# A change to a kernel

A Trainium2 kernel in raw Bass. Each change is traced through the code before it is run; then its result is given, and at the end why.

## The inputs

From the reference program:

~~~python
kernel_name = 'mk_seq_preln_d1_jaxref_r4_5c19c4'
~~~

The reference program's inputs, by name, type and shape:

~~~text
L0_attn_x: float32 [16, 512, 512]
L0_attn_Wq: float32 [256, 512]
L0_attn_Wk: float32 [256, 512]
L0_attn_Wv: float32 [512, 512]
L0_attn_Wog: float32 [512, 512]
L0_attn_Wig: float32 [8, 512]
L0_attn_big: float32 [8]
L0_attn_Wfg: float32 [8, 512]
L0_attn_bfg: float32 [8]
L0_attn_gamma: float32 [8, 64]
L0_attn_Wout: float32 [512, 512]
L0_ffn_w1: float32 [2048, 512]
L0_ffn_b1: float32 [2048]
L0_ffn_w2: float32 [512, 2048]
L0_ffn_b2: float32 [512]
~~~

## The kernel

This version passes the check below. Parts that the changes do not touch are left out, as marked.

~~~python
from contextlib import ExitStack
import concourse.bass as bass
from concourse import mybir
F32 = mybir.dt.float32
F16 = mybir.dt.float16
I32 = mybir.dt.int32
ALU = mybir.AluOpType
ACT = mybir.ActivationFunctionType
AX = mybir.AxisListType
P = 128
CAP = 15.0
MLSTM_EPS = 1e-6
# ... lines 13 to 28 left out
DVE_L, DVE_A = 3, 6 + 2 + 4 * 5 + 4 + 2
POOL_A = 4
def block_program(nc, x, Wq, Wk, Wv, Wog, Wig, big, Wfg, bfg, gamma, Wout, w1, b1, w2, b2, out):
    B, S, D = x.shape
    QK, DV_ALL = Wq.shape[0], Wv.shape[0]
    NH, DHV = gamma.shape
    DQ = QK // NH
    FF = w1.shape[0]
    T = S // P
    KD = D // P
    NF = FF // P
    HG = NH * DQ // P
    H4 = NH // HG
    VA = DHV + 1
    GATE_F = 32
    GROWS = GATE_F + NH
    ROW_C, ROW_EM, ROW_G = range(3)
    STACK = 2 * 32 + NH
    UNITS = FF * D // (P * D)
# ... lines 48 to 68 left out
    with ExitStack() as ctx:
# ... lines 70 to 73 left out
        def sem(name):
            return ctx.enter_context(nc.semaphore(name))
        wT = sb("wT", [P, 2, KD, 4 * D], F16)
        wgT = sb("wgT", [P, KD, 2, P // 2], F16)
        w1T = sb("w1T", [P, KD, FF], F16)
        w2T = sb("w2T", [P, NF, D], F16)
# ... lines 80 to 83 left out
        ident16 = sb("ident16", [P, P], F16)
        causal = sb("causal", [P, P])
        one = sb("one", [P, 1])
# ... lines 87 to 119 left out
        asums, thr, nthr = (w12[:, i, :] for i in (0, 2, 3))
        scratch = cst[:, :, :, :].rearrange("p c g n -> p (c g n)")
        ones, peaks, peak_col = scratch[:, 0:P], scratch[:, P:P + 7], scratch[:, P + 8:P + 9]
# ... lines 123 to 133 left out
        rows = gT[:, :, :, :].bitcast(F32).rearrange("p a n s -> p (a n s)").rearrange("p (n s) -> p n s", s=D)
        pa, pf = pb("pa"), pb("pf")
        psh = ctx.enter_context(nc.psum_tensor("psh", [P, H4, 512], F32))
        ps, ph = psh[:, 0:2, :], psh[:, 2:4, :]
        peak_rows, peak_all, totals = ph[:, 0, 0:P], ph[:, 1, 0:7], pf[:, 0, 0:2]
        s_wload = [sem(f"s_wload{g}") for g in range(5)]
        s_bias, s_small = sem("s_bias"), sem("s_small")
        s_w12 = [[sem(f"s_w{w}load{n}") for n in range(4)] for w in (1, 2)]
# ... lines 142 to 156 left out
        s_wfree = [sem(f"s_wfree{n}") for n in range(6)]
        s_abs = sem("s_abs")
# ... lines 159 to 170 stand in the diff
        res_loaded, res_last = sem("res_loaded"), sem("res_last")
        r_stored, w_stored = sem("r_stored"), sem("w_stored")
# ... lines 173 to 175 left out
        pa_fill, pf_fill, ps_fill, ph_fill = sem("pa_fill"), sem("pf_fill"), sem("ps_fill"), sem("ph_fill")
        pa_free = [sem("pa_free0"), sem("pa_free1")]
        pf_free = [sem("pf_free0"), sem("pf_free1")]
# ... lines 179 to 214 left out
        def pa_done(b, use):
            return pa_taken(b, use) + 1
        def x_index(b, k):
            return k if b == 0 else KD + X_PAIRS[k // 2] + k
        def ps_done(b, n):
            return at(b, PS_USES[n % 2], PS_USES[n % 2] - HG + n // H4 + 1)
        def in_ps(n):
            return n % H4 < 2
        def score_use(n):
            return U_S + 2 * (n // H4) + n % 2
# ... lines 225 to 232 stand in the diff
            return at(fb, PF_USES, pf_index(fb, use) + 1)
        def pf_taken(fb, use):
            return at(fb, PF, PF_SETUP + pf_index(fb, use) // 2)
        def pf_done(fb, use):
            return at(fb, PF, PF_SETUP + pf_index(fb, use) // 2 + 1)
        def tok(t):
            return slice(t * P, (t + 1) * P)
        HALVES = (slice(0, T // 2), slice(T // 2, T))
        RES_TILES = (slice(0, T // 2), slice(T // 2, T - 1), slice(T - 1, T))
# ... lines 242 to 250 left out
        USES_V, USE_GATE, USES_QK, USES_O, USES_OUT = range(4), 4, range(5, 9), range(9, 13), range(13, 17)
# ... lines 252 to 263 left out
                    x2T[:, :, :, :, :].bitcast(F32).rearrange("p a t k c -> p (a t k c)").rearrange("p (t d) -> p t d", d=D))[n]
        def tern(u):
# ... lines 266 to 273 stand in the diff
        block = ctx.enter_context(nc.Block())
        @block.sync
        def _(sp):
            sp.dma_start(xin[:, :, :], x[0].rearrange("(t p) d -> p t d", p=P)).then_inc(x_loaded, 16)
            for g, parts in enumerate(((Wv,), (Wq, Wk), (Wog,), (Wout,))):
                n = 0
                for w in parts:
                    k = w.shape[0] // P
                    sp.dma_start(group_rows(g)[:, n:n + k, :], w.rearrange("(n p) d -> p n d", p=P)).then_inc(s_wload[g], 16)
                    n += k
                if g == G_V:
                    sp.wait_ge(s_const, 1)
                    sp.dma_start(th[0:NH, :], Wig).then_inc(s_wload[4], 16)
                    sp.dma_start(th[GATE_F:GROWS, :], Wfg).then_inc(s_wload[4], 16)
                    sp.dma_start(gate_bias[0:NH, :], big.unsqueeze(1)).then_inc(s_bias, 16)
                    sp.dma_start(gate_bias[GATE_F:GROWS, :], bfg.unsqueeze(1)).then_inc(s_bias, 16)
# ... lines 290 to 294 left out
            for n in range(4):
                if n == 3:
                    load_w1(sp, G_OUT)
                sp.dma_start(early_w2(n), w2.rearrange("(n p) (c d) -> p n c d", p=P, d=D)[:, n, :, :]).then_inc(s_w2early[n], 16)
            def residual(b, tiles):
                if isinstance(b, int) and b == 0:
                    sp.wait_ge(ps_fill, PS_FILLS)
                    sp.wait_ge(pa_fill, pa_filled(b, score_use(NH - 1)))
                else:
                    sp.wait_ge(part2_ok, at(b - 1, 2, 2))
                sp.dma_start(xres[:, tiles, :], x[b].rearrange("(t p) d -> p t d", p=P)[:, tiles, :]
                             ).then_inc(res_last if tiles == RES_TILES[2] else res_loaded, 16)
            def gate_rows(b):
                sp.wait_ge(r_ok, at(b, 1, 1))
                sp.dma_start(gate_r[b], th[0:NH, :]).then_inc(r_stored, 16)
                sp.wait_ge(gate_act, at(b, 5, 4))
                sp.dma_start(gate_w[b], ge[:, 0:LATE]).then_inc(w_stored, 16)
# ... lines 312 to 317 stand in the diff
                                 .rearrange("p (h s) -> p h s", s=S)).then_inc(r_loaded[g], 16)
                sp.wait_ge(w_stored, at(b, 16, 16))
                for h in range(H4):
                    for g in range(HG):
                        sp.dma_start(qw[h * DQ:(h + 1) * DQ, g, :],
                                     gate_w[b, g * H4 + h, :].partition_broadcast(DQ)).then_inc(w_loaded, 16)
            def load_x(b):
                if b < B:
                    sp.dma_start(xin[:, :, :], x[b].rearrange("(t p) d -> p t d", p=P)).then_inc(x_loaded, 16)
# ... lines 327 to 330 left out
            def transpose_x(b):
                sp.wait_ge(part1_ok, at(b, 1, -1))
                load_x(b + 1)
                sp.wait_ge(pa_fill, pa_filled(b - 1, U_O + KD - 1))
                residual(b - 1, RES_TILES[1])
                sp.dma_start(xT[:, :, :, :, :].rearrange("p a t k c -> p (a t k) c"),
                             parts1.rearrange("p a t d -> p (a t d)"), transpose=True).then_inc(xT_loaded, 16)
            def store(fb, t, wait=True):
                if wait:
                    result_ready(fb, t)
                sp.dma_start(out[fb, tok(t), :], x1b[:, t, :]).then_inc(out_stored[t], 16)
# ... lines 342 to 352 stand in the diff
                    if j == T - 1:
                        residual(b, RES_TILES[2])
                    elif fb is not None:
                        store(fb, j, wait=False)
                    sp.dma_start(hoT[:, j, :, :, :].rearrange("p a k c -> p (a k) c"),
                                 head_parts[j % 2].rearrange("p a d -> p (a d)"),
                                 transpose=True).then_inc(hoT_loaded[j], 16)
                if fb is not None:
                    store(fb, T - 1)
# ... lines 362 to 374 stand in the diff
                transpose_x(b + 1)
                heads_out(b, b - 1)
            gate_rows(B - 1)
            transpose_x2(B - 2)
            residual(B - 1, RES_TILES[1])
# ... lines 380 to 382 left out
            for t in range(T):
                sp.wait_ge(out_stored[t], 16 * B)
        @block.gpsimd
        def _(pool):
# ... lines 387 to 400 left out
            nc.gpsimd.affine_select(out=causal[:, :], in_=causal[:, :], compare_op=ALU.is_ge, fill=MASKED,
                                    base=0, pattern=[[1, P]], channel_multiplier=-1).then_inc(s_pchain, 1)
            pool.wait_ge(s_pchain, 2)
            nc.gpsimd.tensor_copy(ident16[:, :], ident[:, :]).then_inc(s_ident, 1)
# ... lines 405 to 417 stand in the diff
                        pool.wait_ge(r_loaded[n // 2], at(b, 16, 16))
                    rows_of = dec[:, 2 * n:2 * n + 2, :].rearrange("p h (t s) -> p (h t) s", s=P)
                    nc.gpsimd.tensor_tensor(rows_of, rows_of,
                                            causal[:, :].unsqueeze(1).to_broadcast([P, 2 * T, P]),
                                            ALU.add).then_inc(masked, 1)
            def weigh_queries(b):
                pool.wait_ge(fcol_ok, at(b, 1, 1))
                pool.wait_ge(pa_free[(U_Q + 1) % 2], pa_done(b, U_Q + 1))
                pool.wait_ge(pa_free[U_Q % 2], pa_done(b, U_Q))
# ... lines 427 to 437 left out
            def residual_bias(b, t):
                use = U_Y + t
                pool.wait_ge(pa_free[use % 2], pa_done(b, use))
# ... lines 441 to 453 left out
            def sequence(b, ahead):
                first = isinstance(b, int) and b == 0
# ... lines 456 to 463 stand in the diff
                    gated_lo(b, j - 1)
                    head_norm(b, j)
                gated_lo(b, T - 1)
                for t in range(T):
                    if t == 1 and b + 2 < B:
# ... lines 469 to 476 left out
        def _(act):
# ... lines 478 to 492 left out
            def weights_hi(*uses):
# ... lines 494 to 511 left out
            def absolute_sums2(*quarters):
                for n in quarters:
                    act.wait_ge(s_w2early[n], 16)
                    nc.scalar.activation(early_w2(n), early_w2(n), ACT.Abs, accum_out=asum2[:, n:n + 1]).then_inc(s_abs, 1)
                    sums.next()
            def absolute_sums1(*pairs):
                for n in pairs:
                    act.wait_ge(s_w12[0][n // 2], 16)
                    act.wait_ge(s_abs, sums.n)
                    act.wait_ge(gate_act, 5)
# ... lines 522 to 547 stand in the diff
                    n = x_index(b, k)
                    act.wait_ge(pa_fill, n + 1)
                    nc.scalar.activation(xT[:, HI, :, k, :], by_tile(pa[:, n % 2, :]), ACT.Copy, scale=X_SCALE).then_inc(x_hi, 1)
# ... lines 551 to 557 stand in the diff
            def tokens2_hi(fb, half):
                act.wait_ge(xn2_ok, at(fb, T, half.stop))
                nc.scalar.activation(parts2[:, HI, half, :], xres[:, half, :], ACT.Copy, scale=X_SCALE).then_inc(part2_hi, 1)
            def gates(b, fb):
                def weights_between(*uses):
                    if isinstance(b, int) and b == 0:
                        weights_hi(*uses)
                def sums_between(n):
                    if isinstance(b, int) and b == 0:
# ... lines 567 to 577 stand in the diff
                act.wait_ge(gate_dve, at(b, 4, 2))
# ... lines 579 to 613 left out
            def sigmoids(b):
                for n in (U_O + 2, U_O + 3):
                    act.wait_ge(pa_free[n % 2], pa_done(b, n))
                nc.scalar.activation(sig[:, :, :], sig[:, :, :], ACT.Sigmoid).then_inc(sig_ok, 1)
# ... lines 618 to 627 left out
            def queries(b, *ns):
                if 0 in ns:
                    act.wait_ge(r_stored, at(b, 16, 16))
                    act.wait_ge(w_stored, at(b, 16, 16))
                for n in ns:
                    use = U_Q + n
                    act.wait_ge(pa_fill, pa_filled(b, use))
                    nc.scalar.activation(qT[:, n, :], pa[:, use % 2, :], ACT.Copy,
                                         scale=evac[:, W_GELU:W_GELU + 1]).then_inc(pa_free[use % 2], 1)
            def decay(b, first):
# ... lines 638 to 640 left out
                for h in (first, first + 1):
                    for j in range(T):
                        last = nc.scalar.activation(dec[:, h, tok(j)], dec[:, h, tok(j)], ACT.Exp,
                                                    bias=gtok[:, j, ROW_C, h:h + 1])
# ... lines 645 to 662 left out
            def squares(b, j):
                act.wait_ge(ph_free, at(b, PH_USES, U_H + j + 1))
                nc.scalar.activation(square, cent[j % 2].rearrange("p (a s) -> p a s", a=2), ACT.Square).then_inc(sq_ok, 1)
            def gated_hi(b, j):
                act.wait_ge(gated_ok, at(b, T, j + 1))
                if j >= 2:
                    act.wait_ge(hoT_loaded[j - 2], at(b, 16, 16))
                nc.scalar.activation(head_parts[j % 2][:, HI, :], cent[j % 2], ACT.Copy).then_inc(ho_hi, 1)
            def sequence(b, fb, ahead):
                run_f = fb is not None
# ... lines 673 to 675 left out
                if run_f:
                    keys(b, 1)
                    gate_columns(b)
# ... lines 679 to 699 stand in the diff
                output_gate(b, 1)
                decay(b, 4)
                decay(b, 6)
                output_gate(b, 2, 3)
# ... lines 704 to 744 stand in the diff
            split_hi(0, range(KD))
            weights_hi(*USES_V)
            weights_hi(USE_GATE)
            replace_rows(G_V)
            absolute_sums2(0)
# ... lines 750 to 754 left out
            act.wait_ge(gs_ok, at(B - 1, NF, 0))
# ... lines 756 to 758 left out
        def _(dve):
# ... lines 760 to 813 left out
            def weights_lo(*uses):
                for n in uses:
# ... lines 816 to 825 left out
                    nc.vector.scalar_tensor_tensor(lo, src, scale, hi, ALU.mult, ALU.subtract).then_inc(s_wfree[w_bank(n)], 1)
            def thresholds():
                dve.wait_ge(s_abs, 4 + UNITS // 2)
                nc.vector.tensor_reduce(asums[:, 0:1], asum1[:, :], AX.X, ALU.add)
                nc.vector.tensor_reduce(asums[:, 1:2], asum2[:, :], AX.X, ALU.add).then_inc(s_asum, 1)
                dve.wait_ge(s_allsum, 1)
# ... lines 832 to 860 stand in the diff
                nc.vector.tensor_tensor(dev[:, :], stats[:, :, 2], stats[:, :, 5], ALU.add).then_inc(order, 1)
# ... lines 862 to 878 left out
            def norm_apply(b):
                dve.wait_ge(rstd1_ok, at(b, 1, 1))
                for t in range(T):
                    nc.vector.tensor_scalar(xin[:, t, :], xin[:, t, :], mean[:, t:t + 1], rstd[:, t:t + 1],
                                            ALU.subtract, ALU.mult).then_inc(xn_ok, 1)
            def split_lo(b, ks):
                for k in ks:
                    n = x_index(b, k)
                    dve.wait_ge(x_hi, b * KD + k + 1)
                    nc.vector.scalar_tensor_tensor(xT[:, LO, :, k, :], by_tile(pa[:, n % 2, :]), X_SCALE, xT[:, HI, :, k, :],
                                                   ALU.mult, ALU.subtract).then_inc(pa_free[n % 2], 1)
# ... lines 890 to 1009 left out
            def gated(b, j):
                dve.wait_ge(hn_ok, at(b, T, j + 1))
                if j == 0:
                    dve.wait_ge(sig_ok, at(b, 1, 1))
                    dve.wait_ge(qw_ok, at(b, 1, 1))
                nc.vector.scalar_tensor_tensor(cent[j % 2], cent[j % 2], H_SCALE, sig[:, j, :],
                                               ALU.mult, ALU.mult).then_inc(gated_ok, 1)
# ... lines 1017 to 1049 left out
            def result(fb, t):
                use = U_F2 + t
                dve.wait_ge(pf_fill, pf_filled(fb, use))
                dve.wait_ge(x1b_ok, at(fb, T, t + 1))
                nc.vector.scalar_tensor_tensor(x1b[:, t, :], pf[:, use % 2, :], winv[:, W_GELU:W_GELU + 1], x1b[:, t, :],
                                               ALU.mult, ALU.add).then_inc(pf_free[use % 2], 1)
            def sequence(b, fb, ahead):
                ca = Chain(b, DVE_A)
                run_f = fb is not None
# ... lines 1059 to 1067 left out
                if not run_f:
                    weights_lo(*USES_O[2:4])
                split_parts(b, ca, U_K, kT[:, :, :], k_halves)
                split_parts(b, ca, U_Q, qT[:, :, :], q_halves)
                keys_first(b)
                keys_last(b)
# ... lines 1074 to 1080 stand in the diff
                            gelu_lo(fb, f, b if ahead else None)
                if run_f:
                    if ahead:
# ... lines 1084 to 1146 stand in the diff
            bounds(EARLY, 1)
            split_lo(0, (0, 1))
            scales(EARLY, 1)
            split_lo(0, (2, 3))
            weights_lo(*USES_V)
# ... lines 1152 to 1165 left out
        def _(pe):
            PARTS = ((HI, HI), (HI, LO), (LO, HI))
            def weights(*uses):
                for n in uses:
# ... lines 1170 to 1179 left out
                    for i in range(4):
                        if g is not None:
                            last = nc.tensor.transpose(bank[:, tok(i)], group_rows(g)[:, i, tok(k)], ident[:, :])
                        else:
                            last = nc.tensor.transpose(bank[:, i * GROWS:(i + 1) * GROWS], th[:, tok(i)],
                                                       ident[0:GROWS, 0:GROWS])
                    last.then_inc(s_wfill, 1)
            def maxima(sums, peak_count, step):
                pe.wait_ge(s_sums, sums)
                if peak_count:
                    pe.wait_ge(s_peak, peak_count)
                known = PEAK_COLS[step - 1]
                n = known.stop - known.start
                nc.tensor.transpose(peak_rows[0:n, :], peak[:, known], ident[:, :]).then_inc(s_rows, 1)
                pe.wait_ge(s_rowmax, step)
                nc.tensor.matmul(peak_all[:, 0:n], ones[0:n, :], peaks[0:n, 0:n], start=True, stop=True).then_inc(s_allmax, 1)
            def weight_sums():
                pe.wait_ge(s_asum, 1)
                nc.tensor.matmul(totals, ones, asums, start=True, stop=True).then_inc(s_allsum, 1)
# ... lines 1199 to 1222 stand in the diff
                    pe.wait_ge(pa_free[use % 2], count)
                return pa[:, use % 2, :]
            def take_pf(fb, use):
                pe.wait_ge(pf_free[use % 2], pf_taken(fb, use))
                return pf[:, use % 2, :]
# ... lines 1228 to 1230 left out
            def transposes(b, ks):
                for k in ks:
                    n = x_index(b, k)
                    bank = pa[:, n % 2, :]
                    if n >= 2:
                        pe.wait_ge(pa_free[n % 2], n // 2)
                    for t in range(T):
                        if k == 0:
                            pe.wait_ge(xn_ok, at(b, T, t + 1))
                        last = nc.tensor.transpose(bank[:, tok(t)], xin[:, t, tok(k)], ident[:, :])
                    last.then_inc(pa_fill, 1)
# ... lines 1242 to 1247 left out
            def gates(b):
                bank = take_pa(b, U_GATE)
                for k in range(KD):
                    for part in (HI, LO):
                        last = nc.tensor.matmul(bank, wgT[:, k, :, :].rearrange("p a r -> p (a r)"), xT[:, part, :, k, :],
                                                start=(k == 0 and part == HI), stop=(k == KD - 1 and part == LO))
                last.then_inc(pa_fill, 1)
            def features(b, use, col):
                bank = take_pa(b, use)
                for k in range(KD):
                    for n, (ws, xs) in enumerate(PARTS):
                        last = nc.tensor.matmul(bank, wT[:, ws, k, col:col + P], xT[:, xs, :, k, :],
# ... lines 1260 to 1353 left out
            def project(b, t):
                pe.wait_ge(hoT_loaded[t], at(b, 16, 16))
                tokens(b, U_Y + t, hoT[:, t, :, :, :], C_OUT)
            def transposes2(fb, ks):
                for k in ks:
                    bank = take_pf(fb, U_T2 + k)
                    for t in range(T):
                        if k == 0:
                            pe.wait_ge(xn2_ok, at(fb, T, t + 1))
                        last = nc.tensor.transpose(bank[:, tok(t)], xres[:, t, tok(k)], ident[:, :])
                    last.then_inc(pf_fill, 1)
            def up(fb, f):
                bank = take_pf(fb, U_F1 + f)
                for k in range(KD):
# ... lines 1368 to 1371 left out
                    for part in (HI, LO):
                        last = nc.tensor.matmul(bank, w1T[:, k, tok(f)], x2T[:, part, :, k, :],
                                                start=(k == 0 and part == HI), stop=(k == KD - 1 and part == LO))
                last.then_inc(pf_fill, 1)
            def down(fb, t, fs, b=None, j=None):
# ... lines 1377 to 1379 left out
                for f in fs:
                    if t == 0 and (f % 4 == 0 or f >= NF - 4):
                        pe.wait_ge(gs_ok, at(fb, NF, max(f + 1, min(f + 4, NF - 4))))
                    for part in (HI, LO):
                        last = nc.tensor.matmul(bank, gT[:, part, f, tok(t)], w2T[:, f, :],
# ... lines 1385 to 1391 left out
            def sequence(b, fb, ahead):
                def hidden(*fs):
                    if fb is not None:
                        for f in fs:
                            up(fb, f)
                def model(t, *quarters):
                    if fb is not None:
                        for q in quarters:
                            down(fb, t, QUARTERS[q])
                def chunk(j, t, q):
                    if fb is not None:
                        down(fb, t, QUARTERS[q], b, j)
                    else:
                        chunk_state(b, j)
                        for h in range(NH):
                            chunk_head(b, j, h)
                first = fb is None
                def prepare(*uses):
                    if first:
                        weights(*uses)
# ... lines 1412 to 1417 stand in the diff
                for t in range(T):
                    if t == 0:
                        tokens(b, U_V, xT[:, :, t, :, :], C_V)
                    else:
# ... lines 1422 to 1429 stand in the diff
                    weights_ready(*USES_QK)
                for n in range(HG):
                    features(b, U_K + n, C_QK + QK + n * P)
                    prepare(USES_O[n + 2])
# ... lines 1434 to 1436 left out
                if first:
                    weights_ready(*USES_O)
# ... lines 1439 to 1500 stand in the diff
            transposes(0, (0, 1))
            maxima(2, 0, 1)
            transposes(0, (2, 3))
            weights(USE_GATE)
# ... lines 1505 to 1530 left out
~~~

## The check

Each version is built for the chip and then run in the instruction-level simulator with its race detector on. The run must end, and the outputs must be finite and agree with the reference within bounds. A version can fail by a data race, a semaphore race, a deadlock, NaN or inf, wrong values, a read of memory that it has not written, or a refusal by the build. The simulator fills memory that was never written with NaN and refuses most reads of bytes that still belong to an earlier tile. The race detector takes semaphore waits and drains, with what follows from them, as order. Queue order serves between TensorE's matmuls and transposes, except in the row-tile case below; on another engine it does not order a compute instruction's write after an earlier compute instruction's read, whatever the distance. It also counts as data races, when nothing orders them, two engines on one PSUM bank and 32-partition quadrant, reads included; two matmuls from different row tiles of one tiling mode into one bank and quadrant; and two Pool instructions in which different Q7 cores both read or both write the same 16 partitions, the cores being counted from each operand's start partition. A wait on an engine's compute instruction covers its earlier compute instructions. Most reads of SBUF or PSUM bytes last written under another tensor's name are refused, padding included.

## Change 1, to the kernel above

~~~diff
--- before.py
+++ after.py
@@ -159,12 +159,10 @@
         s_asum = sem("s_asum")
         s_allsum = sem("s_allsum")
         s_thr = sem("s_thr")
-        s_low = [sem("s_low_pool"), sem("s_low_dve")]
+        s_low = sem("s_low")
         s_tern = sem("s_tern")
         s_ufill = sem("s_ufill")
         s_sign = sem("s_sign")
-        s_low2, s_tern2 = sem("s_low2"), sem("s_tern2")
-        s_ufill2 = sem("s_ufill2")
         xT_loaded, x2T_loaded = sem("xT_loaded"), sem("x2T_loaded")
         hoT_loaded = [sem(f"hoT_loaded{t}") for t in range(T)]
         x_loaded = sem("x_loaded")
@@ -225,8 +223,8 @@
         def score_bank(n):
             return ps[:, n % 2, :] if in_ps(n) else pa[:, score_use(n) % 2, :]
         PF = PF_USES // 2
-        PF_W1, PF_W2 = UNITS // 4, UNITS // 2
-        PF_SETUP = PF_W1 + PF_W2
+        PAIRS = UNITS // 2
+        PF_SETUP = 2 * PAIRS
         def pf_index(fb, use):
             return use + (KD if isinstance(fb, int) and fb == B - 1 else 0)
         def pf_filled(fb, use):
@@ -266,8 +264,8 @@
             return x2T[:, HI, u % 4, :, :].rearrange("p k c -> p (k c)")
         def low(u):
             return x2T[:, LO, u % 4, :, :].rearrange("p k c -> p (k c)")
-        def pair_bank(q):
-            return pf[:, q % 2, :].bitcast(F16).rearrange("p (u k c) -> p u k c", u=2, c=P)
+        def matrix(p):
+            return divmod(p, PAIRS)
         def load_w1(engine, n):
             engine.dma_start(rows[:, 4 * n:4 * n + 4, :],
                              w1.rearrange("(n p) d -> p n d", p=P)[:, 4 * n:4 * n + 4, :]).then_inc(s_w12[0][n], 16)
@@ -312,6 +310,8 @@
                 if not (isinstance(b, int) and b == 0):
                     sp.wait_ge(ph_fill, at(b, PH_USES, 0))
                 sp.wait_ge(r_stored, at(b, 16, 16))
+                if b == 0:
+                    sp.wait_ge(s_abs, 2)
                 for g in range(HG):
                     sp.dma_start(dec[:, g * H4:(g + 1) * H4, :],
                                  gate_r[b, g * H4:(g + 1) * H4, :].rearrange("h s -> (h s)").partition_broadcast(P)
@@ -342,11 +342,10 @@
             def result_ready(fb, t):
                 use = U_F2 + t
                 sp.wait_ge(pf_free[use % 2], pf_done(fb, use))
-            def heads_out(b, fb, transposed=None, load=None):
+            def heads_out(b, fb, *between):
                 for j in range(T):
-                    if load is not None and j == T - 2:
-                        transposed()
-                        load()
+                    if between:
+                        between[j]()
                     if fb is not None and j < T - 1:
                         result_ready(fb, j)
                     sp.wait_ge(ho_lo[j], at(b, 1, 1))
@@ -362,13 +361,21 @@
             sp.wait_ge(pa_fill, x_index(0, KD - 1) + 1)
             load_x(1)
             gate_rows(0)
-            for n in range(4):
-                sp.wait_ge(s_tern, 4 * (n + 1))
+            def second_weights(n):
+                sp.wait_ge(s_sign, 2 * n + 2)
+                sp.wait_ge(s_tern, 2 * n + 2)
                 sp.dma_start(rows[:, 4 * n:4 * n + 4, :],
                              w2.rearrange("(n p) (c d) -> p n c d", p=P, d=D)[:, n, :, :]).then_inc(s_w12[1][n], 16)
-            residual(0, RES_TILES[0])
-            residual(0, RES_TILES[1])
-            heads_out(0, None, lambda: sp.wait_ge(pa_fill, x_index(1, KD - 1) + 1), lambda: load_x(2))
+            def second_sequence():
+                second_weights(3)
+                sp.wait_ge(pa_fill, x_index(1, KD - 1) + 1)
+                load_x(2)
+            def first_residuals():
+                second_weights(0)
+                residual(0, RES_TILES[0])
+                residual(0, RES_TILES[1])
+                second_weights(1)
+            heads_out(0, None, first_residuals, lambda: second_weights(2), second_sequence, lambda: None)
             for b in range(1, B - 1):
                 gate_rows(b)
                 transpose_x2(b - 1)
@@ -405,13 +412,6 @@
             def layer_norm(b):
                 pool.wait_ge(var1, at(b, 1, 1))
                 nc.gpsimd.tensor_tensor(rstd[:, :], ve[:, :], half[:, 0:T], ALU.pow).then_inc(rstd1_ok, 1)
-            def ternary_low():
-                for u in range(0, UNITS, 2):
-                    if u == 0:
-                        pool.wait_ge(s_thr, 1)
-                    if u >= 4:
-                        pool.wait_ge(s_tern, u - 3)
-                    nc.gpsimd.tensor_scalar(low(u), rows[:, u, :], nthr[:, 0:1], None, ALU.is_le).then_inc(s_low[0], 1)
             def decay(b):
                 for n in range(NH // 2):
                     if n % 2 == 0:
@@ -456,8 +456,6 @@
                 if first:
                     layer_norm(b + 1)
                 decay(b)
-                if first:
-                    ternary_low()
                 weigh_queries(b)
                 head_norm(b, 0)
                 for j in range(1, T):
@@ -522,26 +520,26 @@
                     nc.scalar.activation(g32[:, :, :], rows[:, 2 * n:2 * n + 2, :], ACT.Abs,
                                          accum_out=asum1[:, n:n + 1]).then_inc(s_abs, 1)
                     sums.next()
+            def signs(*pairs):
+                for p in pairs:
+                    m, q = matrix(p)
+                    act.wait_ge(s_w12[m][q // 2], 16)
+                    if p == 0:
+                        act.wait_ge(s_thr, 1)
+                    if p >= 2:
+                        act.wait_ge(s_ufill, p - 1)
+                    nc.scalar.activation(tern(2 * q), rows[:, 2 * q, :], ACT.Sign, bias=nthr[:, m:m + 1])
+                    nc.scalar.activation(low(2 * q), rows[:, 2 * q, :], ACT.Sign, bias=thr[:, m:m + 1]).then_inc(s_sign, 1)
             def ternary_out(*pairs):
-                for q in pairs:
-                    act.wait_ge(s_ufill, q + 1)
-                    nc.scalar.activation(w1T[:, :, 2 * q * P:(2 * q + 2) * P].rearrange("p k (u c) -> p u k c", c=P),
-                                         pair_bank(q), ACT.Copy).then_inc(pf_free[q % 2], 1)
-            def signs(*pairs):
-                for q in pairs:
-                    act.wait_ge(s_w12[1][q // 2], 16)
-                    if q < 2:
-                        act.wait_ge(s_ufill, UNITS // 2)
-                    else:
-                        act.wait_ge(s_ufill2, q - 1)
-                    nc.scalar.activation(tern(2 * q), rows[:, 2 * q, :], ACT.Sign, bias=nthr[:, 1:2])
-                    nc.scalar.activation(low(2 * q), rows[:, 2 * q, :], ACT.Sign, bias=thr[:, 1:2]).then_inc(s_sign, 1)
-            def ternary2_out(*pairs):
-                for q in pairs:
-                    act.wait_ge(s_ufill2, q + 1)
+                for p in pairs:
+                    m, q = matrix(p)
+                    act.wait_ge(s_ufill, p + 1)
                     for u in (2 * q, 2 * q + 1):
-                        nc.scalar.activation(w2T[:, 4 * (u % 4):4 * (u % 4) + 4, tok(u // 4)],
-                                             pf[:, u % 2, :].rearrange("p (k c) -> p k c", c=P),
+                        if m == 0:
+                            place = w1T[:, :, tok(u)]
+                        else:
+                            place = w2T[:, 4 * (u % 4):4 * (u % 4) + 4, tok(u // 4)]
+                        nc.scalar.activation(place, pf[:, u % 2, :].rearrange("p (k c) -> p k c", c=P),
                                              ACT.Sign).then_inc(pf_free[u % 2], 1)
             def split_hi(b, ks):
                 for k in ks:
@@ -551,7 +549,7 @@
             def tokens_hi(b):
                 act.wait_ge(xn_ok, at(b, T, T))
                 if b == 2:
-                    act.wait_ge(s_tern2, UNITS // 2)
+                    act.wait_ge(s_tern, 2 * PAIRS)
                 else:
                     act.wait_ge(pf_fill, pf_filled(b - 3, U_F2 + T - 1))
                 nc.scalar.activation(parts1[:, HI, :, :], xin[:, :, :], ACT.Copy, scale=X_SCALE).then_inc(part1_hi, 1)
@@ -567,11 +565,10 @@
                         absolute_sums2(n)
                 act.wait_ge(pa_fill, pa_filled(b, U_GATE))
                 nc.scalar.activation(th, pa[P // 2:P // 2 + GROWS, U_GATE % 2, :], ACT.Copy).then_inc(gate_lo, 1)
-                sums_between(1)
                 act.wait_ge(pa_free[U_GATE % 2], pa_done(b, U_GATE))
                 nc.scalar.activation(th, th, ACT.Tanh, bias=gate_bias[:, 0:1],
                                      scale=evac[0:GROWS, W_GATE:W_GATE + 1]).then_inc(tanh_ok, 1)
-                sums_between(2)
+                sums_between(1)
                 value(b, 0)
                 act.wait_ge(gate_dve, at(b, 4, 1))
                 nc.scalar.activation(ge, ge, ACT.Exp).then_inc(gate_act, 1)
@@ -679,21 +676,20 @@
                     queries(b, 0, 1)
                 else:
                     weights_hi(*USES_O[0:2])
-                    absolute_sums1(6, 7)
-                    absolute_sums2(3)
+                    absolute_sums2(2)
                     keys(b, 0)
                     replace_rows(G_QK)
                     weights_hi(USES_O[2])
-                    absolute_sums1(0)
+                    absolute_sums2(3)
                     weights_hi(USES_O[3])
                     keys(b, 1)
                     replace_rows(G_O)
+                    absolute_sums1(6, 7)
                     gate_columns(b)
+                    absolute_sums1(0)
+                    queries(b, 0)
                     absolute_sums1(1)
-                    queries(b, 0)
-                    absolute_sums1(2)
                     queries(b, 1)
-                    absolute_sums1(3, 4, 5)
                 decay(b, 0)
                 output_gate(b, 0)
                 decay(b, 2)
@@ -704,41 +700,50 @@
                 if run_f:
                     for f in range(NF):
                         gelu(fb, f)
+                    squares(b, 0)
+                    sigmoids(b)
+                    squares(b, 1)
+                    gated_hi(b, 0)
+                    squares(b, 2)
+                    gated_hi(b, 1)
+                    squares(b, 3)
+                    gated_hi(b, 2)
+                    gated_hi(b, 3)
                 else:
-                    ternary_out(*range(UNITS // 2))
-                def between(make=(), use=(), out=()):
-                    if not run_f:
-                        ternary2_out(*use)
-                        signs(*make)
-                        weights_hi(*out)
-                def split_next(*ks):
-                    if not run_f:
-                        split_hi(b + 1, ks)
-                between((0, 1))
-                between((2,), (0,))
-                between((), (1,))
-                if not run_f:
+                    absolute_sums1(2, 3, 4, 5)
+                    signs(0, 1)
+                    squares(b, 0)
                     sigmoids(b)
-                squares(b, 0)
-                if run_f:
-                    sigmoids(b)
-                between(out=USES_OUT[0:2])
-                split_next(0, 1)
-                between((3,))
-                squares(b, 1)
-                gated_hi(b, 0)
-                between((), (2,), USES_OUT[2:4])
-                squares(b, 2)
-                gated_hi(b, 1)
-                split_next(2, 3)
-                between((4,))
-                squares(b, 3)
-                gated_hi(b, 2)
-                between((5,), (3,))
-                gated_hi(b, 3)
-                between((6,), (4,))
-                between((7,), (5,))
-                between((), (6, 7))
+                    ternary_out(0)
+                    signs(2)
+                    ternary_out(1)
+                    signs(3)
+                    weights_hi(*USES_OUT[0:2])
+                    squares(b, 1)
+                    gated_hi(b, 0)
+                    ternary_out(2)
+                    signs(4)
+                    ternary_out(3)
+                    signs(5)
+                    split_hi(b + 1, (0, 1))
+                    weights_hi(*USES_OUT[2:4])
+                    squares(b, 2)
+                    gated_hi(b, 1)
+                    ternary_out(4)
+                    signs(6)
+                    ternary_out(5)
+                    signs(7)
+                    split_hi(b + 1, (2, 3))
+                    squares(b, 3)
+                    gated_hi(b, 2)
+                    ternary_out(6)
+                    signs(8)
+                    ternary_out(7)
+                    gated_hi(b, 3)
+                    for p in range(9, 2 * PAIRS):
+                        signs(p)
+                        ternary_out(p - 1)
+                    ternary_out(2 * PAIRS - 1)
             sum_squares(G_V)
             sum_squares(None)
             sum_squares(G_QK)
@@ -832,29 +837,17 @@
                 setup_step(nc.vector.tensor_scalar(thr, totals, 1.0 / (FF * D), 0.7, ALU.mult, ALU.mult))
                 nc.vector.tensor_scalar(nthr, thr, -1.0, None, ALU.mult).then_inc(s_thr, 1)
                 dve.wait_ge(s_thr, 1)
-            def ternary(*units):
-                for u in units:
-                    by_pool = u % 2 == 0
-                    if not by_pool:
-                        if u >= 4:
-                            dve.wait_ge(s_tern, u - 3)
-                        nc.vector.tensor_scalar(low(u), rows[:, u, :], nthr[:, 0:1], None, ALU.is_le).then_inc(s_low[1], 1)
-                    dve.wait_ge(s_low[u % 2], u // 2 + 1)
-                    if u >= 4:
-                        dve.wait_ge(s_ufill, u // 2 - 1)
-                    nc.vector.scalar_tensor_tensor(tern(u), rows[:, u, :], thr[:, 0:1], low(u), ALU.is_ge,
+            def ternary(*pairs):
+                for p in pairs:
+                    m, q = matrix(p)
+                    u = 2 * q + 1
+                    dve.wait_ge(s_w12[m][q // 2], 16)
+                    if p >= 2:
+                        dve.wait_ge(s_ufill, p - 1)
+                    nc.vector.tensor_scalar(low(u), rows[:, u, :], nthr[:, m:m + 1], None, ALU.is_le).then_inc(s_low, 1)
+                    dve.wait_ge(s_low, p + 1)
+                    nc.vector.scalar_tensor_tensor(tern(u), rows[:, u, :], thr[:, m:m + 1], low(u), ALU.is_ge,
                                                    ALU.subtract).then_inc(s_tern, 1)
-            def ternary2(q):
-                u = 2 * q + 1
-                dve.wait_ge(s_w12[1][q // 2], 16)
-                if q >= 2:
-                    dve.wait_ge(s_ufill2, q - 1)
-                else:
-                    dve.wait_ge(s_ufill, UNITS // 2)
-                nc.vector.tensor_scalar(low(u), rows[:, u, :], nthr[:, 1:2], None, ALU.is_le).then_inc(s_low2, 1)
-                dve.wait_ge(s_low2, q + 1)
-                nc.vector.scalar_tensor_tensor(tern(u), rows[:, u, :], thr[:, 1:2], low(u), ALU.is_ge,
-                                               ALU.subtract).then_inc(s_tern2, 1)
             def mean_var(stats, order, ch):
                 nc.vector.tensor_tensor(mean[:, :], stats[:, :, 1], stats[:, :, 4], ALU.add)
                 nc.vector.tensor_tensor(dif[:, :], stats[:, :, 1], stats[:, :, 4], ALU.subtract)
@@ -1074,7 +1067,6 @@
                 chunk_decay(b)
                 if not run_f:
                     norm_apply(b + 1)
-                    thresholds()
                 def hidden(*fs):
                     if run_f:
                         for f in fs:
@@ -1084,63 +1076,66 @@
                         tokens_lo(b + 1)
                     hidden(0, 1)
                 for n in range(NH):
-                    if not run_f:
-                        ternary(2 * n, 2 * n + 1)
                     weigh(b, n)
                     if n > 0:
                         hidden(1 + n)
                     if n == 4:
                         state(b, 0)
                 hidden(1 + NH)
-                def between(q, *uses):
-                    if not run_f:
-                        ternary2(q)
-                        weights_lo(*uses)
-                def split_next(*ks):
-                    if not run_f:
-                        split_lo(b + 1, ks)
-                between(0)
                 state(b, 1)
                 hidden(10, 11, 12)
-                between(1)
                 state(b, 2)
                 hidden(13, 14, 15)
-                def done(t):
-                    if run_f:
-                        result(fb, t)
                 def next_stats(*tiles):
                     if b + 2 < B:
                         norm_stats(b + 2, *tiles)
-                head_stats(b, 0, ca)
-                done(0)
                 if run_f:
+                    head_stats(b, 0, ca)
+                    result(fb, 0)
                     next_stats(0)
-                between(2, *USES_OUT[0:2])
-                head_stats(b, 1, ca)
-                if run_f:
+                    head_stats(b, 1, ca)
                     next_stats(1)
-                split_next(0, 1)
-                between(3, *USES_OUT[2:4])
-                head_stats(b, 2, ca)
-                done(1)
-                if run_f:
+                    head_stats(b, 2, ca)
+                    result(fb, 1)
                     next_stats(2)
-                split_next(2, 3)
-                head_stats(b, 3, ca)
-                done(2)
-                next_stats(*(range(3, T) if run_f else range(T)))
-                gated(b, 3)
-                between(4)
-                between(5)
-                residual(b, 0, ca)
-                between(6)
-                residual(b, 1, ca)
-                if b + 2 < B:
+                    head_stats(b, 3, ca)
+                    result(fb, 2)
+                    next_stats(3)
+                    gated(b, 3)
+                    residual(b, 0, ca)
+                    residual(b, 1, ca)
+                    if b + 2 < B:
+                        norm_apply(b + 2)
+                    residual(b, 2, ca)
+                    result(fb, 3)
+                    residual(b, 3, ca)
+                else:
+                    thresholds()
+                    ternary(0, 1)
+                    head_stats(b, 0, ca)
+                    ternary(2, 3)
+                    weights_lo(*USES_OUT[0:2])
+                    head_stats(b, 1, ca)
+                    ternary(4, 5)
+                    split_lo(b + 1, (0, 1))
+                    weights_lo(*USES_OUT[2:4])
+                    head_stats(b, 2, ca)
+                    ternary(6, 7)
+                    split_lo(b + 1, (2, 3))
+                    head_stats(b, 3, ca)
+                    ternary(8)
+                    gated(b, 3)
+                    ternary(9)
+                    next_stats(*range(T))
+                    ternary(10)
+                    residual(b, 0, ca)
+                    ternary(11, 12)
+                    residual(b, 1, ca)
                     norm_apply(b + 2)
-                between(7)
-                residual(b, 2, ca)
-                done(3)
-                residual(b, 3, ca)
+                    ternary(13, 14)
+                    residual(b, 2, ca)
+                    ternary(15)
+                    residual(b, 3, ca)
                 assert ca.n == DVE_A, ca.n
             norm_stats(0, *range(T))
             norm_apply(0)
@@ -1199,24 +1194,19 @@
             def weights_ready(*uses):
                 for n in uses:
                     pe.wait_ge(s_wfree[w_bank(n)], w_taken(n) + 1)
-            def ternary_transpose(q):
-                pe.wait_ge(s_tern, 2 * q + 2)
-                if q >= 2:
-                    pe.wait_ge(pf_free[q % 2], q // 2)
-                for i in range(2):
+            def ternary_transpose(*pairs):
+                for p in pairs:
+                    q = p % PAIRS
+                    pe.wait_ge(s_sign, p + 1)
+                    pe.wait_ge(s_tern, p + 1)
+                    if p > 0:
+                        for n in range(2):
+                            pe.wait_ge(pf_free[n], p)
                     for k in range(KD):
-                        last = nc.tensor.transpose(pair_bank(q)[:, i, k, :], tern(2 * q + i)[:, tok(k)], ident16[:, :])
-                last.then_inc(s_ufill, 1)
-            def ternary2_transpose(q):
-                pe.wait_ge(s_sign, q + 1)
-                pe.wait_ge(s_tern2, q + 1)
-                for n in range(2):
-                    pe.wait_ge(pf_free[n], PF_W1 + q)
-                for k in range(KD):
-                    nc.tensor.matmul(pf[:, 0, tok(k)], tern(2 * q)[:, tok(k)], ident16[:, :], start=True, stop=False)
-                    nc.tensor.matmul(pf[:, 0, tok(k)], low(2 * q)[:, tok(k)], ident16[:, :], start=False, stop=True)
-                    last = nc.tensor.matmul(pf[:, 1, tok(k)], tern(2 * q + 1)[:, tok(k)], ident16[:, :], start=True, stop=True)
-                last.then_inc(s_ufill2, 1)
+                        nc.tensor.matmul(pf[:, 0, tok(k)], tern(2 * q)[:, tok(k)], ident16[:, :], start=True, stop=False)
+                        nc.tensor.matmul(pf[:, 0, tok(k)], low(2 * q)[:, tok(k)], ident16[:, :], start=False, stop=True)
+                        last = nc.tensor.matmul(pf[:, 1, tok(k)], tern(2 * q + 1)[:, tok(k)], ident16[:, :], start=True, stop=True)
+                    last.then_inc(s_ufill, 1)
             def take_pa(b, use):
                 count = pa_taken(b, use)
                 if not (isinstance(count, int) and count == 0):
@@ -1412,6 +1402,8 @@
                 if first:
                     weights_ready(USE_GATE)
                 gates(b)
+                if first:
+                    maxima(3, 1, 2)
                 prepare(*USES_QK[0:2])
                 if first:
                     weights_ready(*USES_V)
@@ -1422,8 +1414,6 @@
                         if first and t == 2:
                             pe.wait_ge(s_bound, 2)
                         late_values(b, t)
-                    if first and t == 0:
-                        maxima(3, 1, 2)
                     prepare(*USES_QK[t + 2:t + 3])
                 prepare(*USES_O[0:2])
                 if first:
@@ -1439,62 +1429,69 @@
                 key_tokens_all(b)
                 for n in range(T):
                     tokens(b, U_O + n, xT[:, :, n, :, :], C_O)
-                    if first and n == 1:
-                        weight_sums()
                 outer(b, 0)
-                hidden(0, 1)
-                for n in range(NH):
-                    if n % H4 == 0:
-                        scores(b, n // H4)
-                    if first:
-                        ternary_transpose(n)
-                    hidden(2 + n)
-                def between(q, *uses):
-                    if first:
-                        ternary2_transpose(q)
-                        if uses:
-                            for n in (x_index(b + 1, 0), x_index(b + 1, 1)):
-                                pe.wait_ge(pa_free[n % 2], n // 2 + 1)
-                        weights(*uses)
-                def transpose_next(*ks):
-                    if first:
-                        weights_ready(*(USES_OUT[k] for k in ks))
-                        transposes(b + 1, ks)
-                outer(b, 1)
-                hidden(10, 11, 12)
-                between(0)
-                outer(b, 2)
-                hidden(13, 14, 15)
-                between(1)
-                model(0, 0)
-                chunk(0, 0, 1)
+                def next_weights(*ks):
+                    if ks[0] == 0:
+                        for n in (score_use(NH - 2), score_use(NH - 1)):
+                            pe.wait_ge(pa_free[n % 2], pa_done(b, n))
+                    else:
+                        for n in (x_index(b + 1, 0), x_index(b + 1, 1)):
+                            pe.wait_ge(pa_free[n % 2], n // 2 + 1)
+                    weights(*(USES_OUT[k] for k in ks))
+                def next_transposes(*ks):
+                    weights_ready(*(USES_OUT[k] for k in ks))
+                    transposes(b + 1, ks)
                 if first:
-                    for n in (score_use(NH - 2), score_use(NH - 1)):
-                        pe.wait_ge(pa_free[n % 2], pa_done(b, n))
-                prepare(*USES_OUT[0:2])
-                transpose_next(0, 1)
-                model(0, 2, 3)
-                chunk(1, 1, 0)
-                model(1, 1, 2)
-                between(2, *USES_OUT[2:4])
-                chunk(2, 1, 3)
-                transpose_next(2, 3)
-                model(2, 0, 1)
-                chunk(3, 2, 2)
-                model(2, 3)
-                between(3)
-                if first:
-                    weights_ready(*USES_OUT)
-                project(b, 0)
-                model(3, 0, 1)
-                between(4)
-                project(b, 1)
-                model(3, 2, 3)
-                between(5)
-                project(b, 2)
-                between(6)
-                between(7)
-                project(b, 3)
+                    scores(b, 0)
+                    scores(b, 1)
+                    outer(b, 1)
+                    outer(b, 2)
+                    chunk(0, 0, 0)
+                    weight_sums()
+                    ternary_transpose(0, 1)
+                    chunk(1, 0, 0)
+                    ternary_transpose(2, 3)
+                    next_weights(0, 1)
+                    chunk(2, 0, 0)
+                    ternary_transpose(4, 5)
+                    next_transposes(0, 1)
+                    next_weights(2, 3)
+                    chunk(3, 0, 0)
+                    ternary_transpose(6, 7)
+                    next_transposes(2, 3)
+                    ternary_transpose(8, 9, 10)
+                    project(b, 0)
+                    ternary_transpose(11, 12)
+                    project(b, 1)
+                    ternary_transpose(13, 14)
+                    project(b, 2)
+                    ternary_transpose(15)
+                    project(b, 3)
+                else:
+                    hidden(0, 1)
+                    scores(b, 0)
+                    hidden(2, 3, 4, 5)
+                    scores(b, 1)
+                    hidden(6, 7, 8, 9)
+                    outer(b, 1)
+                    hidden(10, 11, 12)
+                    outer(b, 2)
+                    hidden(13, 14, 15)
+                    model(0, 0)
+                    chunk(0, 0, 1)
+                    model(0, 2, 3)
+                    chunk(1, 1, 0)
+                    model(1, 1, 2)
+                    chunk(2, 1, 3)
+                    model(2, 0, 1)
+                    chunk(3, 2, 2)
+                    model(2, 3)
+                    project(b, 0)
+                    model(3, 0, 1)
+                    project(b, 1)
+                    model(3, 2, 3)
+                    project(b, 2)
+                    project(b, 3)
                 if ahead:
                     x_ready(b + 1)
             weights(*USES_V)
~~~

### Trace

1. The hunks, in diff order.
 - Semaphores: `s_low` becomes one semaphore; `s_low2`, `s_tern2`, `s_ufill2` go.
 - Constants: `PAIRS`, `PF_SETUP = 2 * PAIRS`; `matrix(p)` replaces `pair_bank`.
 - SP: the `dec` load of b = 0 also waits `s_abs` 2; `heads_out` takes per-chunk callbacks; `second_weights(n)` reloads `rows` under `s_sign` and `s_tern`.
 - Pool: `ternary_low` goes.
 - ACT: `signs` and `ternary_out` serve both matrices; `tokens_hi` waits `s_tern` 16; the absolute sums move later; the first sequence's tail is rewritten.
 - DVE: one `ternary(*pairs)`; `thresholds()` moves behind the states; the tail is rewritten.
 - PE: one `ternary_transpose(*pairs)` on both `pf` banks; `weight_sums`, `maxima(3, 1, 2)`, `next_weights` and `next_transposes` are placed anew.

2. Constants. `dve.wait_ge(s_abs, 4 + UNITS // 2)` together with four second-matrix quarters and the pairs 0 to 7 in `absolute_sums1` gives UNITS = 16 and PAIRS = 8. `divmod(p, 8)` gives p = 0 as (0, 0), 7 as (0, 7), 8 as (1, 0) and 15 as (1, 7). Each `ternary_out(p)` increments `pf_free[0]` once (u = 2q) and `pf_free[1]` once (u = 2q + 1), so each ends at 16, equal to `PF_SETUP`. The later formulas `PF_SETUP + pf_index(...) // 2` agree with that. The count closes.

3. Absolute sums and `dec`. The order on ACT is quarter 0, quarter 1 (`sums_between(1)`), quarter 2, quarter 3, then pairs 6, 7, 0, 1, 2 to 5: 12 increments, which is what `thresholds` waits for. SP waits `s_abs` 2, which covers quarters 0 and 1. Whether the dropped quarter 2 lies in `dec` depends on left-out lines of `early_w2`; nothing is concluded from it.

4. Thresholds. Does the new position hang? DVE reaches `thresholds()` after `state(b, 2)` and increments `s_asum`. PE runs `weight_sums()` after `chunk(0, 0, 0)`, whose weighing and states precede `thresholds` on DVE. ACT issues `absolute_sums1(2, 3, 4, 5)` before `signs(0, 1)`, so the sums do not wait on `s_thr`. `totals` lies in `pf` bank 0, and the first write there by `ternary_transpose(0)` waits `s_sign` 1, which stands behind `s_thr`. No cycle here.

5. New operands. `nc.scalar.activation(tern(2 * q), ..., ACT.Sign, bias=nthr[:, m:m + 1])` has the old form with a column index of 0 or 1, and `thr`, `nthr` are two columns wide. For an even unit, sign(w − thr) + sign(w + thr) is summed in PSUM and `ACT.Sign` of that gives −1, 0 or 1. For an odd unit, (w ≥ thr) − (w ≤ −thr) is one of the same three. Both are legal and consistent.

6. `tern`/`low` slots. `u % 4` means pair p shares slots with pair p − 2. `signs(p)` and `ternary(p)` wait `s_ufill` p − 1, that is, transposes of pair p − 2 done. p = 2 waits 1, p = 15 waits 14. The TensorE matmul's increment covers the earlier ones, so reuse is ordered.

7. `rows` reload. `second_weights(n)` waits `s_sign` and `s_tern` at 2n + 2, so pairs 2n and 2n + 1 have been read: units 4n to 4n + 3, the rows overwritten. For n = 3 both must reach 8. Closed as to ordering.

8. First trips of the pair pipeline. The PE lines are `pe.wait_ge(s_sign, p + 1)`, `pe.wait_ge(s_tern, p + 1)` and, for p > 0, `pe.wait_ge(pf_free[n], p)`. Thus pair p needs `ternary_out(p - 1)` complete: one pair in `pf` at a time.
 - PE pair 0: `s_sign` 1, `s_tern` 1, then `s_ufill` = 1.
 - ACT: `signs(0, 1)`, `squares(b, 0)`, `sigmoids(b)`, `ternary_out(0)` (ufill 1), giving `pf_free` = 1, 1.
 - PE pair 1: `pf_free` ≥ 1, giving ufill 2. Then `chunk(1, 0, 0)`.
 - ACT: `signs(2)` (ufill 1), `ternary_out(1)` (ufill 2), giving `pf_free` = 2, 2; `signs(3)` (ufill 2).
 - PE pair 2: `s_sign` 3, `s_tern` 3 (DVE's `ternary(2, 3)`), `pf_free` ≥ 2, giving ufill 3.
 - PE pair 3: needs `pf_free` ≥ 3 on both banks, that is, `ternary_out(2)`.

9. Does ACT reach `ternary_out(2)`? Its next call after `signs(3)` is `weights_hi(*USES_OUT[0:2])`, then `squares(b, 1)`, `gated_hi(b, 0)`, and only then `ternary_out(2)`. The input of `weights_hi` for these uses is what PE's `weights` transposes into a bank, ending in `last.then_inc(s_wfill, 1)`. PE makes that call in `next_weights(0, 1)`, which stands after `ternary_transpose(2, 3)`. So PE's pair 3 waits for ACT's `ternary_out(2)`; ACT stands at `weights_hi`; its fill waits behind PE's pair 3. The body of `weights_hi` is left out, so its wait on the fill is not printed. The same shape is therefore tested where the wait is printed.

10. Middle trip, taking step 9 as if it passed. PE: `chunk(2, 0, 0)`, `ternary_transpose(4, 5)`, then `next_transposes(0, 1)`. Pair 5 needs `pf_free` ≥ 5, that is, `ternary_out(4)`. ACT: `ternary_out(2)`, `signs(4)`, `ternary_out(3)`, `signs(5)`, `split_hi(b + 1, (0, 1))`, `weights_hi(*USES_OUT[2:4])`, `squares(b, 2)`, `gated_hi(b, 1)`, and only then `ternary_out(4)`. `split_hi` has the printed `act.wait_ge(pa_fill, n + 1)` with n = `x_index(1, 0)`. That fill is made by `transposes(b + 1, ks)` through `last.then_inc(pa_fill, 1)`, called from `next_transposes(0, 1)`, behind pair 5. ACT waits for PE and PE waits for ACT: a closed cycle on printed lines alone.

11. Can anything else raise `pf_free`? The result uses on `pf` belong to the feed-forward of a finished batch, absent here because `fb` is None. `thresholds` reads `totals` with no printed increment of it, and `PF_SETUP` = 16 leaves room for exactly the 16 `ternary_out` increments. Can queue order save it? The Trainium skill gives ScalarE's queue as strict FIFO and has TensorE's matmuls start in program order; a semaphore wait in either stream holds what follows. The cycle stands.

12. Last trips. PE's `ternary_transpose(6, 7)` needs `ternary_out(6)` for pair 7, while ACT has `split_hi(b + 1, (2, 3))` before `ternary_out(6)`, and its fill comes from `next_transposes(2, 3)` after pair 7. A third cycle of the same kind. For p = 9 to 15, `signs(p)` then `ternary_out(p - 1)` stays in step with PE.

13. Weighing. Counts, slots and operands agree; the interleaving does not. With one pair in flight in `pf`, the second pair of each PE group needs an evacuation that ACT issues after work fed by PE's next group. Step 9 meets it first, very probably; step 10 proves it on any schedule. No data fault was found to precede it. The run is forecast to stop with PE and ACT waiting on each other in the first batch.

Verdict before the run: it deadlocks (chance of passing: 3 in 100).

### Result

The version deadlocked.

~~~text
DeadlockException: Deadlock detected!
simulate(): machine quiescent with 25 timeline(s) still parked — deadlock:
  core 0 I-103: parked on SemWait { wait: SyncWait { sync_type: semaphore, id: 206, ant_name: Some("ho_lo0"), wait_mode: sem_ge_imm, wait_value: Some(1), wait_reg: None }, receive_overhead_ns: 0 }
  core 0 I-1809: parked on SemWait { wait: SyncWait { sync_type: semaphore, id: 132, ant_name: Some("s_wfill"), wait_mode: sem_ge_imm, wait_value: Some(14), wait_reg: None }, receive_overhead_ns: 8 }
  core 0 I-5046: parked on SemWait { wait: SyncWait { sync_type: semaphore, id: 131, ant_name: Some("s_whi"), wait_mode: sem_ge_imm, wait_value: Some(14), wait_reg: None }, receive_overhead_ns: 7 }
  core 0 I-833: parked on SemWait { wait: SyncWait { sync_type: semaphore, id: 205, ant_name: Some("ho_hi"), wait_mode: sem_ge_imm, wait_value: Some(1), wait_reg: None }, receive_overhead_ns: 35 }
[cut]
~~~

## Trying a fix

Steps 9, 10 and 12 found it. `s_wfill` 14 is the first `USES_OUT` fill after thirteen setup uses; `s_whi` 14, `ho_hi` and `ho_lo0` follow from it. The message is cut before PE's wait. ACT must evacuate pairs 2, 4 and 6 before work fed later by PE.

~~~diff
--- before.py
+++ after.py
@@ -719,23 +719,23 @@
                     ternary_out(1)
                     signs(3)
+                    ternary_out(2)
                     weights_hi(*USES_OUT[0:2])
                     squares(b, 1)
                     gated_hi(b, 0)
-                    ternary_out(2)
                     signs(4)
                     ternary_out(3)
                     signs(5)
+                    ternary_out(4)
                     split_hi(b + 1, (0, 1))
                     weights_hi(*USES_OUT[2:4])
                     squares(b, 2)
                     gated_hi(b, 1)
-                    ternary_out(4)
                     signs(6)
                     ternary_out(5)
                     signs(7)
+                    ternary_out(6)
                     split_hi(b + 1, (2, 3))
                     squares(b, 3)
                     gated_hi(b, 2)
-                    ternary_out(6)
                     signs(8)
                     ternary_out(7)
~~~

Each moved `ternary_out` needs only its own pair: `s_tern` 3, 5 and 7 follow `head_stats` 0, 1 and 2, whose `squares` still precede it on ACT. PE then gets `pf_free` 3, 5 and 7 and goes on to the weights and transposes. Both `pf_free` counts stay 16. The risk is a second fault the deadlock hid, such as the moved absolute sums racing a load through left-out lines of `early_w2`; passing is more likely than not. Chance of passing: 77 in 100.

The patched version gave wrong values.

~~~text
output 0 (16, 512, 512): relative error 1.250e+00 (under 2e-2 is asked for); farthest at (3, 372, 431): 3191.932373046875 for 519.3153686523438
~~~

### A second try, on top of the first

The run shows that the deadlock is gone; the wrong values it hid now show, first reported with a relative error of 1.250e+00. `weight_sums` multiplies `asums` by `ones`, and `ones` is `scratch[:, 0:P]`, a view of `cst`, which by its name and size very likely holds the chunk states. Before change 1, `thresholds` stood before the weighing, so `totals` was made before `state(b, 0)`. Change 1 puts `thresholds()` behind `state(b, 2)`; `weight_sums` waits for it through `s_asum`, so it reads state data as its ones. Both thresholds, and with them the ternary weights, then come out wrong, in order and without a race. A repair must supply live ones at the new place. The `x2T` bytes serve: `s_abs` 12 ends the early sums, and `tern` and `low` are first written behind `s_thr`.

~~~diff
--- before.py
+++ after.py
@@ -267,4 +267,6 @@
         def matrix(p):
             return divmod(p, PAIRS)
+        def sum_ones():
+            return x2T[:, :, :, :, :].bitcast(F32).rearrange("p a t k c -> p (a t k c)")[:, 0:P]
         def load_w1(engine, n):
             engine.dma_start(rows[:, 4 * n:4 * n + 4, :],
@@ -832,4 +834,5 @@
             def thresholds():
                 dve.wait_ge(s_abs, 4 + UNITS // 2)
+                nc.vector.memset(sum_ones(), 1.0)
                 nc.vector.tensor_reduce(asums[:, 0:1], asum1[:, :], AX.X, ALU.add)
                 nc.vector.tensor_reduce(asums[:, 1:2], asum2[:, :], AX.X, ALU.add).then_inc(s_asum, 1)
@@ -1191,5 +1194,5 @@
             def weight_sums():
                 pe.wait_ge(s_asum, 1)
-                nc.tensor.matmul(totals, ones, asums, start=True, stop=True).then_inc(s_allsum, 1)
+                nc.tensor.matmul(totals, sum_ones(), asums, start=True, stop=True).then_inc(s_allsum, 1)
             def weights_ready(*uses):
                 for n in uses:
~~~

The memset follows `s_abs` 12 and precedes the `s_asum` increment on DVE, so PE reads finished ones; `s_allsum` and then `s_thr` put that read before the first `tern` write. No count changes and no space is added. The risk is another buffer whose life the later `thresholds` outlasts, such as `asum1` or `asum2`, whose places are left out. Passing is likely. Chance of passing: 80 in 100.

The patched version passed the check.

The first run confirms that the three moves end the deadlock, though none was tested alone; the second, not on a chip, confirms that fresh ones bring the values within bounds. Both faults are cured. That the states are what overwrote the old ones rests on left-out lines, the size of `cst` and the body of `state`; the pass shows only that the old ones no longer served there. The price is one added DVE memset and the exclusive use of those `x2T` bytes until the sums are made. The first cause says "ACT must evacuate"; PE could instead issue pairs 3, 5 and 7 after the weights and transposes that ACT awaits (not run). The second says "must supply live ones"; making the sums before the first state, as the code did before change 1, would also do, but takes back that part of the change.

## Why change 1 failed

The rule comes from the code: in-order streams with circular semaphore waits cannot go on. Before the change, `ternary2_out(1)` stood before `weights_hi`, and PE's `between(2, ...)` after `prepare(*USES_OUT[0:2])`. The Trainium skill's hang page lists unsatisfiable waits as a cause, so a chip would hang as well (not run).

The second rule: a semaphore that orders a read after a write does not by itself keep an operand's earlier value alive.

The trace in hindsight. The forecast was right, by the right cause. Step 9 decided it, resting on the left-out body of `weights_hi`; the `s_wfill` wait at 14 settles that doubt.

Step 13 is false in "the second pair of each PE group": only pairs 3, 5 and 7 are so placed. Pair 1 needs `ternary_out(0)`, which follows only `squares(b, 0)` and `sigmoids(b)`, and pair 9 needs `ternary_out(8)`, which follows `signs(9)`. Step 13 is also false in "operands agree", as the wrong values of the first try and the pass of the second show: steps 4 and 5 did not look at `ones`, the operand of the moved `weight_sums()`. The run of change 1 stopped before any value was compared.

Step 10 is false in "on printed lines alone": the value waited for uses `X_PAIRS`, which is left out.

The cycles of steps 10 and 12 were not reached in the run; the patched version's order removes both.

To carry over. When work is re-interleaved by hand across in-order engine streams, list each engine's calls side by side and check that every evacuation a producer waits for is issued before the consumer's wait on output that the producer makes after that wait; then check that every operand of a moved call holds the value meant for it at the new place.
